# Router logits of the FFN computed expert-major with the router weights stationary, then transposed back per token tile

A Trainium2 kernel in raw Bass, reviewed for correctness before it was run.

## The reference

~~~python
import numpy as np
import jax
import jax.numpy as jnp
def _softmax(x, axis=-1):
    return jax.nn.softmax(x, axis=axis)
def _gelu(x):
    return jax.nn.gelu(x, approximate=True)
def _silu(x):
    return jax.nn.silu(x)
def _sigmoid(x):
    return jax.nn.sigmoid(x)
def _layernorm(x, axis=-1, eps=1e-05):
    m = jnp.mean(x, axis=axis, keepdims=True)
    v = jnp.var(x, axis=axis, keepdims=True)
    return (x - m) / jnp.sqrt(v + eps)
def _scatter_add(tgt, idx, src, axis=0):
    return tgt.at[idx].add(src)
def _segment_sum(src, seg, n):
    return jax.ops.segment_sum(src, seg, n)
kernel_name = 'mk_gps_d1_gnn_r8_33d41a'
def setup_inputs(seed: int=0):
    np.random.seed(seed)
    _w = jnp.asarray
    def _rec_inputs():
        import jax
        import jax.numpy as jnp
        _gk = jax.random.key(seed)
        x = -0.0003713 + 1 * jax.random.normal(jax.random.fold_in(_gk, 1), (6250, 256), jnp.float32)
        src = jax.random.randint(jax.random.fold_in(_gk, 2), (100000,), 0, 6250, jnp.int32)
        dst = jax.random.randint(jax.random.fold_in(_gk, 3), (100000,), 0, 6250, jnp.int32)
        _o = jnp.argsort(dst, stable=True)
        src = src[_o]
        dst = dst[_o]
        return (x, src, dst)
    x, src, dst = _rec_inputs()
    def _L0_gnn_setup():
        import jax, jax.numpy as jnp
        import numpy as np
        N = 6250
        E = 100000
        DIN = 256
        DOUT = 256
        key = jax.random.key(seed)
        k1, k2, k3, k4 = jax.random.split(key, 4)
        x = jax.random.normal(k1, (N, DIN), dtype=jnp.float32)
        src = jax.random.randint(k2, (E,), 0, N, dtype=jnp.int32)
        dst = jax.random.randint(k3, (E,), 0, N, dtype=jnp.int32)
        edge_index = jnp.stack([src, dst])
        gain = 1.414
        limit = gain * np.sqrt(6.0 / (DIN + DOUT))
        W = jax.random.uniform(k4, (DIN, DOUT), dtype=jnp.float32, minval=-limit, maxval=limit)
        return {'x': x, 'W': W, 'edge_index': edge_index}
    _L0_gnn_all = _L0_gnn_setup()
    _L0_gnn_in = {k: v for k, v in _L0_gnn_all.items() if k in ('W',)}
    del _L0_gnn_all
    def _L0_mix_setup():
        import jax, jax.numpy as jnp
        import numpy as np
        D_MODEL = 256
        NUM_HEADS = 8
        DEPTH = D_MODEL // NUM_HEADS
        B, L = (32, 512)
        def _feature_map(x):
            return jax.nn.elu(x) + 1.0
        key = jax.random.key(seed)
        ks = jax.random.split(key, 9)
        sc = 1.0 / np.sqrt(D_MODEL)
        return {'x': jax.random.normal(ks[0], (B, L, D_MODEL), dtype=jnp.float32), 'wq': jax.random.normal(ks[1], (D_MODEL, D_MODEL), dtype=jnp.float32) * sc, 'bq': jnp.zeros((D_MODEL,), dtype=jnp.float32), 'wk': jax.random.normal(ks[2], (D_MODEL, D_MODEL), dtype=jnp.float32) * sc, 'bk': jnp.zeros((D_MODEL,), dtype=jnp.float32), 'wv': jax.random.normal(ks[3], (D_MODEL, D_MODEL), dtype=jnp.float32) * sc, 'bv': jnp.zeros((D_MODEL,), dtype=jnp.float32), 'wo': jax.random.normal(ks[4], (D_MODEL, D_MODEL), dtype=jnp.float32) * sc, 'bo': jnp.zeros((D_MODEL,), dtype=jnp.float32)}
    _L0_mix_all = _L0_mix_setup()
    _L0_mix_in = {k: v for k, v in _L0_mix_all.items() if k in ('wq', 'bq', 'wk', 'bk', 'wv', 'bv', 'wo', 'bo')}
    del _L0_mix_all
    def _L0_ffn_setup():
        import jax, jax.numpy as jnp
        import numpy as np
        TOP_K = 2
        LN_EPS = 1e-05
        key = jax.random.key(seed)
        ks = jax.random.split(key, 8)
        B, S, D, E, H = (16, 1024, 256, 8, 1024)
        x = jax.random.normal(ks[0], (B, S, D), dtype=jnp.float32)
        Wr = jax.random.normal(ks[1], (D, E), dtype=jnp.float32) * 0.1
        br = jnp.zeros((E,), dtype=jnp.float32)
        ln_g = jnp.ones((E, D), dtype=jnp.float32)
        ln_b = jnp.zeros((E, D), dtype=jnp.float32)
        W1 = jax.random.normal(ks[2], (E, D, H), dtype=jnp.float32) * (1.0 / np.sqrt(D))
        b1 = jnp.zeros((E, H), dtype=jnp.float32)
        W2 = jax.random.normal(ks[3], (E, H, D), dtype=jnp.float32) * (1.0 / np.sqrt(H))
        b2 = jnp.zeros((E, D), dtype=jnp.float32)
        return {'x': x, 'Wr': Wr, 'br': br, 'ln_g': ln_g, 'ln_b': ln_b, 'W1': W1, 'b1': b1, 'W2': W2, 'b2': b2}
    _L0_ffn_all = _L0_ffn_setup()
    _L0_ffn_in = {k: v for k, v in _L0_ffn_all.items() if k in ('Wr', 'br', 'ln_g', 'ln_b', 'W1', 'b1', 'W2', 'b2')}
    del _L0_ffn_all
    return {'x': x, 'src': src, 'dst': dst, 'L0_gnn_W': _L0_gnn_in['W'], 'L0_mix_wq': _L0_mix_in['wq'], 'L0_mix_bq': _L0_mix_in['bq'], 'L0_mix_wk': _L0_mix_in['wk'], 'L0_mix_bk': _L0_mix_in['bk'], 'L0_mix_wv': _L0_mix_in['wv'], 'L0_mix_bv': _L0_mix_in['bv'], 'L0_mix_wo': _L0_mix_in['wo'], 'L0_mix_bo': _L0_mix_in['bo'], 'L0_ffn_Wr': _L0_ffn_in['Wr'], 'L0_ffn_br': _L0_ffn_in['br'], 'L0_ffn_ln_g': _L0_ffn_in['ln_g'], 'L0_ffn_ln_b': _L0_ffn_in['ln_b'], 'L0_ffn_W1': _L0_ffn_in['W1'], 'L0_ffn_b1': _L0_ffn_in['b1'], 'L0_ffn_W2': _L0_ffn_in['W2'], 'L0_ffn_b2': _L0_ffn_in['b2']}
def reference(x, src, dst, L0_gnn_W, L0_mix_wq, L0_mix_bq, L0_mix_wk, L0_mix_bk, L0_mix_wv, L0_mix_bv, L0_mix_wo, L0_mix_bo, L0_ffn_Wr, L0_ffn_br, L0_ffn_ln_g, L0_ffn_ln_b, L0_ffn_W1, L0_ffn_b1, L0_ffn_W2, L0_ffn_b2):
    import jax
    import jax.numpy as jnp
    def _L0_gnn_ref(x, W, edge_index):
        import jax, jax.numpy as jnp
        import numpy as np
        N = 6250
        E = 100000
        DIN = 256
        DOUT = 256
        h = x @ W
        n = h.shape[0]
        src, dst = (edge_index[0], edge_index[1])
        mask = (src != dst).astype(h.dtype)
        loops = jnp.arange(n, dtype=src.dtype)
        fsrc = jnp.concatenate([src, loops])
        fdst = jnp.concatenate([dst, loops])
        w_cnt = jnp.concatenate([mask, jnp.ones(n, h.dtype)])
        deg = jax.ops.segment_sum(w_cnt, fdst, num_segments=n)
        dinv = jnp.where(deg > 0, jax.lax.rsqrt(deg), 0.0)
        edge_weight = dinv[fsrc] * dinv[fdst] * w_cnt
        out = jax.ops.segment_sum(edge_weight[:, None] * h[fdst], fsrc, num_segments=n)
        return out
    def _L0_mix_ref(x, wq, bq, wk, bk, wv, bv, wo, bo):
        import jax, jax.numpy as jnp
        import numpy as np
        D_MODEL = 256
        NUM_HEADS = 8
        DEPTH = D_MODEL // NUM_HEADS
        B, L = (32, 512)
        def _feature_map(x):
            return jax.nn.elu(x) + 1.0
        b, l, _ = x.shape
        q = (x @ wq + bq).reshape(b, l, NUM_HEADS, DEPTH)
        k = (x @ wk + bk).reshape(b, l, NUM_HEADS, DEPTH)
        v = (x @ wv + bv).reshape(b, l, NUM_HEADS, DEPTH)
        q = _feature_map(q)
        k = _feature_map(k)
        kv = jnp.einsum('blhd,blhe->bhde', k, v)
        k_sum = jnp.sum(k, axis=1)
        qkv = jnp.einsum('blhd,bhde->blhe', q, kv)
        normalizer = jnp.einsum('blhd,bhd->blh', q, k_sum) + 1e-06
        out = qkv / normalizer[..., None]
        out = out.reshape(b, l, D_MODEL)
        return out @ wo + bo
    def _L0_ffn_ref(x, Wr, br, ln_g, ln_b, W1, b1, W2, b2):
        import jax, jax.numpy as jnp
        import numpy as np
        TOP_K = 2
        LN_EPS = 1e-05
        B, S, D = x.shape
        N = B * S
        xt = x.reshape(N, D)
        logits = xt @ Wr + br
        probs = jax.nn.softmax(logits, axis=-1)
        top_p, top_idx = jax.lax.top_k(probs, TOP_K)
        weights = top_p / top_p.sum(axis=-1, keepdims=True)
        mu = xt.mean(axis=-1, keepdims=True)
        var = ((xt - mu) ** 2).mean(axis=-1, keepdims=True)
        xn = (xt - mu) * jax.lax.rsqrt(var + LN_EPS)
        xe = xn[None, :, :] * ln_g[:, None, :] + ln_b[:, None, :]
        h = jax.nn.gelu(jnp.einsum('end,edh->enh', xe, W1) + b1[:, None, :], approximate=False)
        y = jnp.einsum('enh,ehd->end', h, W2) + b2[:, None, :]
        y_tok = jnp.transpose(y, (1, 0, 2))
        sel = jnp.take_along_axis(y_tok, top_idx[:, :, None], axis=1)
        out = (weights[:, :, None] * sel).sum(axis=1)
        return out.reshape(B, S, D)
    edge_index = jnp.stack([src, dst])
    xn = _layernorm(x, axis=-1)
    x = x + _L0_gnn_ref(xn, L0_gnn_W, edge_index) + _L0_mix_ref(xn[None], L0_mix_wq, L0_mix_bq, L0_mix_wk, L0_mix_bk, L0_mix_wv, L0_mix_bv, L0_mix_wo, L0_mix_bo)[0]
    x = x + _L0_ffn_ref(_layernorm(x, axis=-1)[None], L0_ffn_Wr, L0_ffn_br, L0_ffn_ln_g, L0_ffn_ln_b, L0_ffn_W1, L0_ffn_b1, L0_ffn_W2, L0_ffn_b2)[0]
    return x
_drawn_inputs = setup_inputs
def setup_inputs(seed=0):
    import zlib
    import numpy as np
    out = dict(_drawn_inputs(seed))
    spreads = {'L0_mix_bq': (0.0, 0.8),
     'L0_mix_bk': (0.0, 0.8),
     'L0_mix_bv': (0.0, 0.1),
     'L0_mix_bo': (0.0, 0.1),
     'L0_ffn_br': (0.0, 0.1),
     'L0_ffn_ln_g': (1.0, 0.2),
     'L0_ffn_ln_b': (0.0, 0.1),
     'L0_ffn_b1': (0.0, 0.1),
     'L0_ffn_b2': (0.0, 0.1)}
    factors = {'L0_mix_wq': 3.548}
    for name, (base, spread) in spreads.items():
        noise = np.random.default_rng([zlib.crc32(name.encode()), seed]).standard_normal(out[name].shape)
        drawn = base * np.exp(spread * noise) if base else spread * noise
        out[name] = jnp.asarray(drawn.astype(out[name].dtype))
    for name, factor in factors.items():
        out[name] = (out[name] * factor).astype(out[name].dtype)
    return out
~~~

## The kernel before

This version passed the check below.

Parts that the change does not touch are left out, as marked.

~~~python
import concourse.bass as bass
from concourse import mybir
from contextlib import ExitStack
F32, BF16, I32, I16 = mybir.dt.float32, mybir.dt.bfloat16, mybir.dt.int32, mybir.dt.int16
ALU = mybir.AluOpType
ACT = mybir.ActivationFunctionType
AX = mybir.AxisListType
P = 128
N_NODES = 6250
D = 256
KD = D // P
NT = -(-N_NODES // P)
LAST = N_NODES - (NT - 1) * P
N_EDGES = 100000
DEPTH = 32
LN_EPS = 1e-5
EC = 784
FULL = N_EDGES // P
REST = N_EDGES - FULL * P
TPARTS, TPART = 7, NT // 7
HB = EC // NT
GT = 2
GN = GT * P
NGR = -(-NT // GT)
NBK = NGR + 1
ROW = 4
SORTN = 864
GSTEPS = 9
NG = SORTN // (8 * GSTEPS)
GV = 8 * GSTEPS
GR = GV // ROW
RPC = P // ROW
CODE = 13
MASK = (1 << 2 * CODE) - 1
FLAG = 0x40000000
PAD = NGR * GN
UNROLL = 4
BATCHES = 4
NROWS = SORTN // ROW
ROWS_MAX = (N_EDGES + (ROW - 1) * NGR * P) // ROW
CHUNKS_MAX = (ROWS_MAX + (RPC - 1) * NGR) // RPC
STEPS = -(-CHUNKS_MAX // (BATCHES * UNROLL))
CHUNKS = STEPS * BATCHES * UNROLL
CG = 8
CPAD = CG * P
E = 8
TOPK = 2
H = 1024
KH = H // P
ST = (N_NODES * TOPK - E) // P + E
SLOTS = ST * P
LGROUPS = [range(a, b) for a, b in zip((0, 6, 16, 32), (6, 16, 32, NT))]
NPAIR = (NT + 1) // 2
PICKS = TOPK * NT
PC = 14
assert EC % NT == 0 and SORTN % (8 * GSTEPS) == 0 and NT % 4 == 1 and ST % 2 == 1
CT_DVE = 14
HG = 4
# ... lines 59 to 89 left out
def gps_layer(nc, x, src, dst, src_rest, dst_rest, gnn_w, wq, bq, wkv, bkv, wo, bo,
              wr, br, ln_gT, ln_bT, w1, b1, w2, b2, out):
    ctx = ExitStack()
    with ctx:
        def sb(name, words, dt=F32):
            return ctx.enter_context(nc.sbuf_tensor(name, [P, words], dt))
        def sem(name):
            return ctx.enter_context(nc.semaphore(name))
        def dram(name, shape, dt):
            return nc.dram_tensor(name, shape, dt, kind="Internal").ap()
# ... lines 100 to 108 left out
        ACC = sb("ACC", (NT + 1) * D)
        CONST = sb("CONST", 4 * P)
        SMALL = sb("SMALL", 27 * 50)
        BIG = sb("BIG", 5650)
# ... lines 113 to 117 left out
        def grid(area, at, a, b, dt=F32):
            return piece(area, at, a * b, dt).rearrange("p (a b) -> p a b", b=b)
        ident, iota, tri, ones = (CONST[:, k * P:(k + 1) * P] for k in range(4))
        acc = grid(ACC, 0, NT + 1, D)
        def small(k, n=NT, dt=F32):
# ... lines 123 to 157 left out
        workI = piece(BIG, 4098, SORTN, I32)
        sorted_g, sorted_i = piece(BIG, 4962, GV), piece(BIG, 4962, GV, I32)
        stage_raw = [piece(BIG, 5034 + GV * s, GV, I32) for s in range(2)]
        row_at = [piece(BIG, 5178 + GR * s, GR, I32) for s in range(2)]
        row_all = piece(BIG, 5214, NROWS, I32)
        NF = SORTN - EC
        fill, fill_flat, fillI = grid(BIG, 5430, NGR, ROW - 1), piece(BIG, 5430, NF), piece(BIG, 5510, NF, I32)
        chunk_g = BIG[0:CG, 5440:5440 + P]
        chunk_w = BIG[0:CG, 5568:5568 + P // UNROLL]
        chunk_wI = BIG[0:CG, 5600:5600 + P // UNROLL].bitcast(I32)
        head_mask, wo_s = piece(W1A, S1, P), grid(W1A, S1 + P, KD, D)
        NH = P // DEPTH
        kv_ext = grid(W1A, S1 + 640, KD, P + NH)
        ksum = piece(W1A, S1 + 1152, KD)
        q_neg, q_exp, q_relu = (piece(W1A, S1 + 1200 + 256 * k, D) for k in range(3))
        mixed, mixedT = piece(W1A, S1 + 1968, D), grid(W1A, S1 + 2224, KD, P)
        q_den = piece(W1A, S1 + 2480, KD * NH)
        raw, dst_f, dst_u = piece(BIG, 0, CPAD, I32), piece(BIG, 1024, CPAD), piece(BIG, 2048, CPAD, I32)
        raw3 = grid(BIG, 0, CG, P, I32)
        src_u, lo_f = piece(BIG, 4098, CPAD, I32), piece(W2A, S2 + 2 * CHUNKS, CPAD)
        G = [grid(BIG, UNROLL * D * s, UNROLL, D) for s in range(BATCHES)]
        dst_T, lo_neg = piece(W2A, S2, CHUNKS, I32), piece(W2A, S2 + CHUNKS, CHUNKS)
        OH = [grid(area, at, UNROLL, GN) for area, at in ((BIG, 4098), (W2A, S2 + 2 * CHUNKS))]
        group_row = W2A[0:1, S2 + 2976:S2 + 2976 + CPAD // UNROLL].bitcast(I32)
        iota2 = piece(W2A, S2 + 3232, GN)
        NE = NT * E
        R0 = KD * H * 4 + E * D
        logits, pick0, pick1, both, tmp, rank, totals, runs = (grid(W1A, R0 + NE * k, NT, E) for k in range(8))
        xs2 = [grid(BIG, 512 * s, 2, D) for s in range(4)]
        x2T = [grid(BIG, 2048 + 512 * s, 2 * KD, P) for s in range(4)]
        wr_s, br_s = grid(BIG, 5448, KD, E), piece(BIG, 5464, E)
        stats2 = grid(BIG, 5150, NT, 6)
        expert_m8 = grid(BIG, 4192, NT, E)
        exp_tot, exp_tiles, exp_base, slot_e, exp_i = (piece(BIG, 4592 + 16 * k, E) for k in range(5))
        expI = piece(BIG, 4680, E, I32)
        pc_digits = grid(BIG, 0, P, PC, BF16)
        pc_at = [grid(BIG, 896 * (1 + s), P, PC, BF16) for s in range(2)]
        pc_tile = [grid(BIG, 2688 + 736 * s, ST, PC, BF16) for s in range(2)]
        pc_tokens = [grid(W1A, R0 + 8 * NE + 1472 * s, 2 * ST, PC, BF16) for s in range(2)]
        slotI, digitI = piece(BIG, 4900, PICKS, I32), piece(BIG, 5000, PICKS, I32)
        slot_at, slot_tile, pick_col = (piece(BIG, 5100 + 50 * k, PICKS, BF16) for k in range(3))
        row_1, dump_row, dump_pick = piece(BIG, 5250, 1), piece(BIG, 5251, 1), piece(BIG, 5252, 1)
        zero_row = BIG[0:1, 5260:5260 + ST].bitcast(BF16)
        row_f, tok_f, unused, unused_at, pick_f = (piece(BIG, 1600 + 110 * k, ST) for k in range(5))
        gates_T = BIG[0:NT, 5376:5376 + TOPK * P]
        slot_token, slot_row, slot_pick = piece(SMALL, 700, ST, I32), piece(SMALL, 0, ST, I32), piece(SMALL, 490, ST, I32)
        slot_eI = piece(BIG, 4690, 1, I32)
        b1_s = piece(SMALL, 600, E * KH)
        w1_buf = [grid(W1A, KD * H * s, KD, H) for s in range(4)]
        b2_all = piece(W1A, KD * H * 4, E * D)
        x_in = [piece(area, at + 256 * s, D) for area, at in ((BIG, 0), (SMALL, 820)) for s in range(2)]
        x_inT = [grid(BIG, 512 + 256 * s, KD, P) for s in range(2)]
        hidT = [grid(BIG, 3072 + H * s, KH, P) for s in range(2)]
        y_out = [piece(BIG, 5120, D), piece(BIG, 5376, D)]
        y_plain, slot_gate = piece(BIG, 1024, D), piece(BIG, 1280, ST)
        expert_row = tri[0:1, 0:P].bitcast(I32)
        B = [ctx.enter_context(nc.psum_tensor(f"B{k}", [P, 512], F32)) for k in range(8)]
        tk_v, tk_a, tk_t, tk_g, tk_s = (sem(n) for n in ("tk_v", "tk_a", "tk_t", "tk_g", "tk_s"))
        dve_steps, act_steps, pool_steps = sem("dve_steps"), sem("act_steps"), sem("pool_steps")
        consts_ready = sem("consts_ready")
        pads_set = sem("pads_set")
        edges_in, x_in_s, weights_in = sem("edges_in"), sem("x_in"), sem("weights_in")
        cleared_edges = sem("cleared_edges")
        group_of_ready, signs_ready = sem("group_of_ready"), sem("signs_ready")
        offsets_ready, rows_ready = sem("offsets_ready"), sem("rows_ready")
        bias3_in, bias3_ready = sem("bias3_in"), sem("bias3_ready")
        counts_ready, prefix_ready = sem("counts_ready"), sem("prefix_ready")
        cgroup_ready, cgroup_T, cgroup_row, cgroup_out = sem("cgroup_ready"), sem("cgroup_T"), sem("cgroup_row"), sem("cgroup_out")
        group_row_in = sem("group_row_in")
        bn_done = sem("bn_done")
        oh_ready, oh_free = sem("oh_ready"), sem("oh_free")
        std_in, std_out = sem("std_in"), sem("std_out")
        norm_ready = sem("norm_ready")
        xn_ready, t_ready, xnT_ready = sem("xn_ready"), sem("t_ready"), sem("xnT_ready")
        kv_ready, hq_ready, kvfm_ready, kv_done, proj_out = (
            sem("kv_ready"), sem("hq_ready"), sem("kvfm_ready"), sem("kv_done"), sem("proj_out"))
        sums_done = sem("sums_done")
        stage_ready, scat = sem("stage_ready"), [sem("scat0"), sem("scat1")]
        table_ready, table_out = sem("table_ready"), sem("table_out")
        wo_in, kvbd_ready = sem("wo_in"), sem("kvbd_ready")
        q_terms, q_ps, q_mixed, q_mixedT_ps, q_mixedT, q_out, q_added = (
            sem("q_terms"), sem("q_ps"), sem("q_mixed"), sem("q_mixedT_ps"), sem("q_mixedT"), sem("q_out"), sem("q_added"))
        raw_in, unpacked, unp_T, unp_out, dst_known = sem("raw_in"), sem("unpacked"), sem("unp_T"), sem("unp_out"), sem("dst_known")
        gath, onehot_ready, seg, added = (
            [[sem(f"gath{s}_{k}") for k in range(UNROLL // 2)] for s in range(BATCHES)], sem("onehot_ready"), sem("seg"), sem("added"))
        w1_in, w2_in, lnb_in, b2_in = [sem(f"w1_in{s}") for s in range(4)], sem("w2_in"), sem("lnb_in"), sem("b2_in")
        router_in, norm2_ready = sem("router_in"), sem("norm2_ready")
        x2T_ps, x2T_ready, logit_ps = sem("x2T_ps"), sem("x2T_ready"), sem("logit_ps")
        res_ready, pc_rows = sem("res_ready"), sem("pc_rows")
        pick_ready, gap_ready, gap_exp, ranks_ps, places_ready = (
            sem("pick_ready"), sem("gap_ready"), sem("gap_exp"), sem("ranks_ps"), sem("places_ready"))
        slot_e_ready, slot_e_out, slot_e_in = sem("slot_e_ready"), sem("slot_e_out"), sem("slot_e_in")
        xs_ready, xs_out = sem("xs_ready"), [sem(f"xs_out{s}") for s in range(4)]
        pc_ready, pc_used, tokens_ps, slots_ready, zero_ready = sem("pc_ready"), sem("pc_used"), sem("tokens_ps"), sem("slots_ready"), sem("zero_ready")
        gates_ready, gates_T_ps, gates_T_ready, gates_out = sem("gates_ready"), sem("gates_T_ps"), sem("gates_T_ready"), sem("gates_out")
        rows_known, gate_in, sums_set = sem("rows_known"), [sem(f"gate_in{s}") for s in range(4)], sem("sums_set")
        xs_in, xsT_ps, xsT_ready = [sem(f"xs_in{s}") for s in range(4)], sem("xsT_ps"), sem("xsT_ready")
        hid_ps, hid_ready = sem("hid_ps"), sem("hid_ready")
        y_ps, y_free, y_ready, y_sent = sem("y_ps"), sem("y_free"), sem("y_ready"), [sem("y_sent0"), sem("y_sent1")]
        o_sent = sem("o_sent")
        block = ctx.enter_context(nc.Block())
        @block.sync
        def _(sp):
            sp.dma_start(srcI[:, 0:FULL], src).then_inc(edges_in, 16)
            sp.dma_start(dstI[:, 0:FULL], dst).then_inc(edges_in, 16)
            sp.wait_ge(pads_set, 1)
            with nc.allow_non_contiguous_dma(reason="one edge per partition"):
                sp.dma_start(srcI[0:REST, FULL:FULL + 1], src_rest).then_inc(edges_in, 16)
                sp.dma_start(dstI[0:REST, FULL:FULL + 1], dst_rest).then_inc(edges_in, 16)
            sp.dma_start(bias_in3[:, 0:2 * D], bkv.to_broadcast([3, 2 * D])).then_inc(bias3_in, 16)
            sp.dma_start(bias_in3[:, 2 * D:3 * D], bo.to_broadcast([3, D])).then_inc(bias3_in, 16)
            sp.dma_start(xr[:, 0:NT - 1, :], x[0:(NT - 1) * P, :].rearrange("(t p) d -> p t d", p=P)).then_inc(x_in_s, 16)
            sp.dma_start(xr[0:LAST, NT - 1, :], x[(NT - 1) * P:N_NODES, :]).then_inc(x_in_s, 16)
            sp.dma_start(wkv_s, wkv.rearrange("(k p) n -> p k n", p=P)).then_inc(weights_in, 16)
            sp.dma_start(gw_s, gnn_w.rearrange("(k p) n -> p k n", p=P)).then_inc(weights_in, 16)
            sp.dma_start(wq_s, wq.rearrange("(k p) n -> p k n", p=P)).then_inc(weights_in, 16)
            sp.dma_start(bqc, bq).then_inc(weights_in, 16)
            sp.wait_ge(consts_ready, 1)
            sp.dma_start(edge_rows.rearrange("(p a) r -> p (a r)", p=P).rearrange("p (m z) -> p m z", z=D),
                         zeros.bitcast(I32).rearrange("p (m z) -> p m z", m=1).to_broadcast([P, CPAD * P // P // D, D])
                         ).then_inc(cleared_edges, 16)
# ... lines 279 to 293 left out
            sp.dma_start(group_row, chunk_groups.rearrange("(o n) -> o n", o=1)).then_inc(group_row_in, 16)
            sp.dma_start(wr_s, wr.rearrange("(k p) e -> p k e", p=P)).then_inc(router_in, 16)
            sp.dma_start(br_s, br.to_broadcast([P, E])).then_inc(router_in, 16)
            sp.wait_ge(q_added, NT)
# ... lines 298 to 302 left out
            sp.wait_ge(added, BATCHES * STEPS * UNROLL)
            for j in range(NPAIR):
                n = min(2, NT - 2 * j)
                sp.wait_ge(xs_ready, 2 * j + n)
                sp.dma_start(token_x[2 * j * P:(2 * j + n) * P, :].rearrange("(t p) d -> p t d", p=P), xs2[j % 4][:, 0:n, :]
# ... lines 308 to 339 left out
        def _(pool):
# ... lines 341 to 343 left out
            pool.sem_inc(consts_ready, 1)
            ch.add(pool.memset(ident, 0.0))
            ch.add(pool.memset(tri, 1.0))
            ch.add(pool.memset(ones, 1.0))
# ... lines 348 to 351 left out
            ch.sync()
            ch.add(pool.affine_select(out=ident, in_=ident, compare_op=ALU.not_equal, fill=1.0, base=0,
                                      pattern=[[-1, P]], channel_multiplier=1))
            ch.add(pool.affine_select(out=tri, in_=tri, compare_op=ALU.is_gt, fill=0.0, base=0,
# ... lines 356 to 400 left out
            for s in range(4):
                pool.wait_ge(xs_out[s], 16 * ((NPAIR + 3 - s) // 4))
            def gather_x(t):
                if t >= 4:
# ... lines 405 to 432 left out
        def _(dve):
# ... lines 434 to 625 left out
            def unpacked_half(k):
                dve.wait_ge(unp_T, k + 1)
                n = min(512, CHUNKS - 512 * (k % 2))
                to = (dst_T, lo_neg)[k // 2][:, 512 * (k % 2):512 * (k % 2) + n]
                ch.add(dve.tensor_copy(to, B[k][:, 0:n]) if k < 2 else ts(to, B[k][:, 0:n], -1.0, ALU.mult))
# ... lines 631 to 721 left out
            ch.link(dve.tensor_copy(expert_m8, slot_e.unsqueeze(1).to_broadcast(full)))
            dve.wait_ge(logit_ps, NT)
            dve.wait_ge(router_in, 32)
            ch.link(tt(logits, B[4][:, 0:NE].rearrange("p (t e) -> p t e", e=E), unscale.unsqueeze(2).to_broadcast(full), ALU.mult))
# ... lines 726 to 728 left out
            for k, (top, pick) in enumerate(((best, pick0), (second, pick1))):
                ch.link(dve.tensor_reduce(top, logits, axis=AX.X, op=ALU.max))
                ch.link(tt(tmp, logits, top.unsqueeze(2).to_broadcast(full), ALU.is_equal))
                ch.link(tt(tmp, tmp, expert_m8, ALU.mult))
                ch.link(dve.tensor_reduce(which, tmp, axis=AX.X, op=ALU.min))
                ch.link(tt(pick, expert_m8, which.unsqueeze(2).to_broadcast(full), ALU.is_equal))
                if k == 0:
# ... lines 736 to 776 left out
            for s in range(4):
                dve.wait_ge(xs_out[s], 16 * ((NPAIR + 3 - s) // 4))
            ch.add(dve.tensor_copy(pick_col, iota[:, 0:PICKS]))
            ch.add(ts(row_1, pcol, 1.0, ALU.add))
# ... lines 781 to 866 left out
        def _(act):
            ch = Chain(act, act_steps)
            def cp(o, i, fn=ACT.Copy, **kw):
                return nc.scalar.activation(o, i, fn, **kw)
            act.wait_ge(group_of_ready, 1)
            for k in range(NGR - CT_DVE + 1):
                cp(sign_scratch[k % 2], group_of, ACT.Sign, bias=sign_bias[:, k:k + 1], accum_out=signs[:, k:k + 1])
                if k:
                    act.drain()
            act.sem_inc(signs_ready, 1)
            act.wait_ge(std_in, 1)
            cp(col[12][:, 0:NT], col[10][:, 0:NT], ACT.Sqrt).then_inc(std_out, 1)
            act.wait_ge(norm_ready, 1)
            act.wait_ge(weights_in, 64)
            def normalize(t, s):
                when(act, tk_a, t_ready, t - 1)
                xt = xr[:, bass.ds(t, 1), :].rearrange("p o d -> p (o d)")
                cp(xn[s], xt, ACT.Identity, scale=rstd[:, bass.ds(t, 1)], bias=nmr[:, bass.ds(t, 1)]).then_inc(xn_ready, 1)
            def transposed(t, s):
                when(act, tk_a, t_ready, t + 1)
                when(act, tk_a, hq_ready, t - 1)
                cp(xnT[s], B[0][:, s * D:(s + 1) * D].rearrange("p (g n) -> p g n", g=KD)).then_inc(xnT_ready, 1)
            def keys_values(t):
                when(act, tk_a, kv_ready, t + 1)
                when(act, tk_a, kv_done, t)
                cp(ka, B[1][:, 0:D], ACT.Relu, scale=-1.0)
                cp(kc, B[1][:, 0:D], ACT.Relu)
                act.drain()
                cp(kb, ka, ACT.Exp, scale=-1.0)
                m = mask[:, bass.ds(t, 1)]
                cp(vbuf[:, :, 0:P], B[1][:, D:2 * D].rearrange("p (g n) -> p g n", g=KD), scale=m)
                cp(vbuf[:, 0, P:P + 1], m)
                cp(vbuf[:, 1, P:P + 1], m)
                act.drain()
                act.sem_inc(kvfm_ready, 1)
            def features_queries(t):
                when(act, tk_a, hq_ready, t + 1)
                cp(acc[:, bass.ds(t, 1), :].rearrange("p o d -> p (o d)"), B[2][:, 0:D])
                for g in range(KD):
                    last = cp(q_all[:, g, bass.ds(t * P, P)], B[2][:, D + g * P:D + (g + 1) * P], ACT.Identity,
                              bias=bqc[:, g:g + 1])
                last.then_inc(proj_out, 1)
# ... lines 909 to 922 left out
            act.wait_ge(std_in, 2)
            cp(col[12][:, 0:NT], col[9][:, 0:NT], ACT.Sqrt).then_inc(std_out, 1)
            act.wait_ge(wo_in, 16)
            def query_terms(t, part):
                qt = q_all[:, :, bass.ds(t * P, P)]
                g3 = lambda a: a.rearrange("p (g n) -> p g n", g=KD)
                if part == 0:
                    when(act, tk_a, q_ps, t)
                    cp(g3(q_neg), qt, ACT.Relu, scale=-1.0)
                elif part == 1:
                    cp(g3(q_relu), qt, ACT.Relu)
                else:
                    act.drain()
                    cp(q_exp, q_neg, ACT.Exp, scale=-1.0).then_inc(q_terms, 1)
            def transposed_mix(t):
                when(act, tk_a, q_mixedT_ps, t + 1)
                when(act, tk_a, q_out, t)
                cp(mixedT, B[4][:, 0:D].rearrange("p (g n) -> p g n", g=KD)).then_inc(q_mixedT, 1)
            def onehots(n, h):
                when(act, tk_a, seg, (n - 1) * UNROLL)
                for u in range(UNROLL):
                    cp(OH[h % 2][:, u, :], iota2, ACT.Abs, bias=lo_neg[:, bass.ds(n * UNROLL + u, 1)])
                act.drain()
                cp(OH[h % 2], OH[h % 2], ACT.Relu, scale=-1.0, bias=ones[:, 0:1]).then_inc(onehot_ready, 1)
            def index_step(i):
                for h in range(BATCHES):
                    if h == 3 and (not isinstance(i, int) or i > 0):
                        transposed_mix(i - 1)
                    if h < 3 and (not isinstance(i, int) or i < NT):
                        query_terms(i, h)
                    onehots(i * BATCHES + h, h)
            act.wait_ge(unp_out, 1)
            index_step(0)
            with act.Fori(1, NT) as i:
                index_step(i)
            index_step(NT)
            with act.Fori(NT + 1, STEPS) as i:
                for h in range(BATCHES):
                    onehots(i * BATCHES + h, h)
            def transposed_x2(j):
                n = min(2, NT - 2 * j)
                act.wait_ge(x2T_ps, j + 1)
                if j >= 4:
                    act.wait_ge(logit_ps, 2 * (j - 4) + 2)
                cp(x2T[j % 4][:, 0:n * KD, :], B[j % 4][:, 0:n * D].rearrange("p (g n) -> p g n", n=P)).then_inc(x2T_ready, 1)
            def roots(k):
                part = slice(LGROUPS[k].start, LGROUPS[k].stop)
                act.wait_ge(std_in, k + 3)
                cp(stat_root[:, :, part], stat_in[:, :, part], ACT.Sqrt).then_inc(std_out, 1)
            roots(0)
            for k, g in enumerate(LGROUPS):
                act.wait_ge(norm2_ready, k + 1)
                for t in g:
                    j = t // 2
                    if t % 2 == 0 and j >= 4:
                        act.wait_ge(x2T_ps, j - 3)
                        act.wait_ge(xs_out[j % 4], 16 * (j // 4))
                    cp(xs2[j % 4][:, t % 2, :], acc[:, t, :], ACT.Identity, scale=rstd2[:, t:t + 1], bias=nmr2[:, t:t + 1]
                       ).then_inc(xs_ready, 1)
                    if t % 2 == 1 and t >= 3:
                        transposed_x2(t // 2 - 1)
                    if t == g.stop - 3 and k + 1 < len(LGROUPS):
                        roots(k + 1)
            transposed_x2(NPAIR - 2)
            transposed_x2(NPAIR - 1)
            for t in range(NT):
                last = cp(acc[:, t, :], acc[:, t, :], scale=dinv[:, t:t + 1])
            last.then_inc(res_ready, 1)
            act.wait_ge(gap_ready, 1)
            cp(gate1, col[11][:, 0:NT], ACT.Exp).then_inc(gap_exp, 1)
            for g in range(PICKS // PC):
                act.wait_ge(pc_ready, 2 * g + 1)
                if g >= 2:
                    act.wait_ge(pc_used, g - 1)
                cp(pc_tokens[g % 2][:, ST:2 * ST, :], pc_tile[g % 2], scale=row_1).then_inc(pc_rows, 1)
            act.wait_ge(lnb_in, 48)
            act.wait_ge(slot_e_in, 16)
            def expert(t, s):
                e = nc.scalar.value_load(expert_row[0:1, bass.ds(t, 1)], min_val=0, max_val=E - 1)
                when(act, tk_a, hid_ps, t + 1)
                when(act, tk_a, y_ps, t - 1)
                for c in range(KH):
                    last = cp(hidT[s][:, c, :], B[2 * s + c // 4][:, c % 4 * P:(c % 4 + 1) * P], ACT.Gelu,
                              bias=b1_s[:, bass.ds(e * KH + c, 1)])
                last.then_inc(hid_ready, 1)
            for t in range(4):
                expert(t, t % 2)
            with act.Fori(1, ST // 4 - 1) as i:
                for s in range(4):
                    expert(i * 4 + s, s % 2)
            for t in range(ST - 5, ST):
                expert(t, t % 2)
        @block.tensor
        def _(pe):
            mm = nc.tensor.matmul
            pe.wait_ge(consts_ready, 2)
            pe.wait_ge(counts_ready, 1)
            mm(B[6][:, 0:NBK], tri, col[2][:, 0:NBK], start=True, stop=True)
            mm(B[6][:, 64:64 + NBK], ones, col[2][:, 0:NBK], start=True, stop=True).then_inc(prefix_ready, 1)
            pe.wait_ge(bias3_ready, 1)
            pe.wait_ge(weights_in, 64)
            zb = zeros.bitcast(BF16)
            mm(B[3][:, 0:P + 1], zeros[:, 0:P], zeros[:, 0:P + 1], start=True, stop=False)
            mm(B[4][:, 0:P + 1], zeros[:, 0:P], zeros[:, 0:P + 1], start=True, stop=False)
            mm(B[5][:, 0:NT], zb[:, 0:P], zb[:, 0:NT], start=True, stop=False)
            def transpose_x(t, s):
                when(pe, tk_t, xn_ready, t + 1)
                when(pe, tk_t, xnT_ready, t - 1)
                for k in range(KD):
                    last = nc.tensor.transpose(B[0][:, s * D + k * P:s * D + (k + 1) * P], xn[s][:, k * P:(k + 1) * P], ident)
                last.then_inc(t_ready, 1)
            def keys_values(t, s):
                when(pe, tk_t, xnT_ready, t + 1)
                when(pe, tk_t, kvfm_ready, t)
                mm(B[1][:, :], ones_b, bias3[:, 0:2 * D], start=True, stop=False)
                for k in range(KD):
                    last = mm(B[1][:, :], xnT[s][:, k, :], wkv_s[:, k, :], start=False, stop=k == KD - 1)
                last.then_inc(kv_ready, 1)
            def features_queries(t, s):
                when(pe, tk_t, proj_out, t)
                for k in range(KD):
                    mm(B[2][:, 0:D], xnT[s][:, k, :], gw_s[:, k, :], start=k == 0, stop=k == KD - 1)
                for g in range(KD):
                    for k in range(KD):
                        last = mm(B[2][:, D + g * P:D + (g + 1) * P], wq_s[:, k, g * P:(g + 1) * P], xnT[s][:, k, :],
                                  start=k == 0, stop=k == KD - 1)
                last.then_inc(hq_ready, 1)
            def sum_kv(t):
                when(pe, tk_t, kvfm_ready, t + 1)
                for g in range(KD):
                    for kk in (kb, kc):
                        last = mm(B[3 + g][:, 0:P + 1], kk[:, g * P:(g + 1) * P], vbuf[:, g, :], start=False, stop=False)
                last.then_inc(kv_done, 1)
            def project(t, s):
# ... lines 1057 to 1063 left out
            def histogram(t, s):
                when(pe, tk_t, oh_ready, t + 1)
                for b in range(HB):
                    last = mm(B[5][:, 0:NT], oh_lo[s][:, :, b], oh_hi[s][:, :, b], start=False, stop=False)
                last.then_inc(oh_free, 1)
            transpose_x(0, 0)
# ... lines 1070 to 1075 left out
            for t in range(NT - HG, NT):
                histogram(t, t % 2)
            mm(B[3][:, 0:P + 1], zeros[:, 0:P], zeros[:, 0:P + 1], start=False, stop=True)
            mm(B[4][:, 0:P + 1], zeros[:, 0:P], zeros[:, 0:P + 1], start=False, stop=True)
            mm(B[5][:, 0:NT], zb[:, 0:P], zb[:, 0:NT], start=False, stop=True).then_inc(sums_done, 1)
            pe.wait_ge(cgroup_ready, 1)
            nc.tensor.transpose(B[6][0:CG, 128:256], col[10][:, 0:CG], ident).then_inc(cgroup_T, 1)
            for k in range(4):
                pe.wait_ge(unpacked, k // 2 + 1)
                f = (dst_f, lo_f)[k // 2]
                for j in range(4):
                    c = (k % 2) * 4 + j
                    last = nc.tensor.transpose(B[k][:, j * P:(j + 1) * P], f[:, c * P:(c + 1) * P], ident)
                last.then_inc(unp_T, 1)
            pe.wait_ge(unp_out, 1)
            pe.wait_ge(kvbd_ready, 1)
            pe.wait_ge(wo_in, 16)
            def query_products(t):
                when(pe, tk_t, q_terms, t + 1)
                for g in range(KD):
                    for k, term in enumerate((q_exp, q_relu)):
                        last = mm(B[5][:, g * D:g * D + P + NH], term[:, g * P:(g + 1) * P], kv_ext[:, g, :],
                                  start=k == 0, stop=k == 1)
                last.then_inc(q_ps, 1)
            def transpose_mix(t):
                when(pe, tk_t, q_mixed, t + 1)
                for g in range(KD):
                    last = nc.tensor.transpose(B[4][:, g * P:(g + 1) * P], mixed[:, g * P:(g + 1) * P], ident)
                last.then_inc(q_mixedT_ps, 1)
            def mix_out(t):
                when(pe, tk_t, q_mixedT, t + 1)
                when(pe, tk_t, q_added, t)
                mm(B[7][:, 0:D], ones_b, bias3[:, 2 * D:3 * D], start=True, stop=False)
                mm(B[7][:, 0:D], ident, xr[:, bass.ds(t, 1), :].rearrange("p o d -> p (o d)"), start=False, stop=False)
                for g in range(KD):
                    last = mm(B[7][:, 0:D], mixedT[:, g, :], wo_s[:, g, :], start=False, stop=g == KD - 1)
                last.then_inc(q_out, 1)
            def sum_chunks(n, h):
                when(pe, tk_t, onehot_ready, n + 1)
                for u in range(UNROLL):
# ... lines 1116 to 1118 left out
                    for k in range(GT):
                        last = mm(B[u][:, k * D:(k + 1) * D], OH[h % 2][:, u, k * P:(k + 1) * P], G[h][:, u, :],
                                  start=True, stop=True)
                    last.then_inc(seg, 1)
            def sum_step(i):
                attend = not isinstance(i, int) or i < NT
                sum_chunks(i * BATCHES, 0)
                if attend:
                    query_products(i)
                sum_chunks(i * BATCHES + 1, 1)
                if not isinstance(i, int) or i > 0:
                    mix_out(i - 1)
                sum_chunks(i * BATCHES + 2, 2)
                if attend:
                    transpose_mix(i)
                sum_chunks(i * BATCHES + 3, 3)
            sum_step(0)
            with pe.Fori(1, NT) as i:
                sum_step(i)
            sum_step(NT)
            with pe.Fori(NT + 1, STEPS) as i:
                for h in range(BATCHES):
                    sum_chunks(i * BATCHES + h, h)
            pe.wait_ge(router_in, 32)
            def transpose_x2(j):
                n = min(2, NT - 2 * j)
                pe.wait_ge(xs_ready, 2 * j + n)
                if j >= 4:
                    pe.wait_ge(x2T_ready, j - 3)
                for k in range(n * KD):
                    last = nc.tensor.transpose(B[j % 4][:, k * P:(k + 1) * P], xs2[j % 4][:, k // KD, k % KD * P:(k % KD + 1) * P], ident)
                last.then_inc(x2T_ps, 1)
            def router_product(j):
                pe.wait_ge(x2T_ready, j + 1)
                for t in range(2 * j, min(2 * j + 2, NT)):
                    for k in range(KD):
                        last = mm(B[4][:, t * E:(t + 1) * E], x2T[j % 4][:, t % 2 * KD + k, :], wr_s[:, k, :],
                                  start=k == 0, stop=k == KD - 1)
                    last.then_inc(logit_ps, 1)
            transpose_x2(0)
            for j in range(NPAIR):
                if j + 1 < NPAIR:
                    transpose_x2(j + 1)
                router_product(j)
            pe.wait_ge(pick_ready, 1)
            flat = both.rearrange("p t e -> p (t e)")
            mm(B[2][:, 0:NE], tri, flat, start=True, stop=True)
            mm(B[3][:, 0:NE], ones, flat, start=True, stop=True).then_inc(ranks_ps, 1)
            pe.wait_ge(zero_ready, 1)
            mm(B[5][:, 0:2 * ST], zero_row[:, 0:P], zero_row[:, 0:2 * ST], start=True, stop=False)
            for g in range(PICKS // PC):
                pe.wait_ge(pc_ready, 2 * g + 2)
                pe.wait_ge(pc_rows, g + 1)
                for c in range(PC):
                    last = mm(B[5][:, 0:2 * ST], pc_at[g % 2][:, :, c], pc_tokens[g % 2][:, :, c], start=False, stop=False)
                last.then_inc(pc_used, 1)
            mm(B[5][:, 0:2 * ST], zero_row[:, 0:P], zero_row[:, 0:2 * ST], start=False, stop=True).then_inc(tokens_ps, 1)
            pe.wait_ge(gates_ready, 1)
            for c, gate in enumerate((gate0, gate1)):
                last = nc.tensor.transpose(B[6][0:NT, c * P:(c + 1) * P], gate, ident)
            last.then_inc(gates_T_ps, 1)
            pe.wait_ge(slot_e_in, 16)
            pe.wait_ge(w2_in, 16)
            def expert_of(t):
                return nc.tensor.value_load(expert_row[0:1, bass.ds(t, 1)], min_val=0, max_val=E - 1)
            def inputs(t, s):
                when(pe, tk_t, xs_in[s], (t - s) * 4 + 16)
                when(pe, tk_t, xsT_ready, t - 1)
                for k in range(KD):
                    last = nc.tensor.transpose(B[6][:, s % 2 * D + k * P:s % 2 * D + (k + 1) * P],
                                               x_in[s][:, k * P:(k + 1) * P], ident)
                last.then_inc(xsT_ps, 1)
            def first_product(t, s4):
                s = s4 % 2
                when(pe, tk_t, xsT_ready, t + 1)
                when(pe, tk_t, w1_in[s4], (t - s4) * 4 + 16)
                when(pe, tk_t, hid_ready, t - 1)
                for c in range(KH):
                    for k in range(KD):
                        last = mm(B[2 * s + c // 4][:, c % 4 * P:(c % 4 + 1) * P], w1_buf[s4][:, k, c * P:(c + 1) * P],
                                  x_inT[s][:, k, :], start=k == 0, stop=k == KD - 1)
                last.then_inc(hid_ps, 1)
            def second_product(t, s):
# ... lines 1202 to 1204 left out
                for k in range(KH):
                    last = mm(B[7][:, 0:D], hidT[s][:, k, :], W2A[:, bass.ds(e * (KH * D) + k * D, D)],
                              start=k == 0, stop=k == KH - 1)
                last.then_inc(y_ps, 1)
# ... lines 1209 to 1224 left out
def kernel(x, src, dst, L0_gnn_W, L0_mix_wq, L0_mix_bq, L0_mix_wk, L0_mix_bk, L0_mix_wv, L0_mix_bv, L0_mix_wo,
# ... lines 1226 to 1243 left out
    args = [nc.dram_tensor(k, a.shape, mybir.dt.from_np(a.dtype), kind="ExternalInput").ap() for k, a in arrays.items()]
    out = nc.dram_tensor("out_dram", (N_NODES, D), F32, kind="ExternalOutput").ap()
# ... lines 1246 to 1249 left out
~~~

## The change

The router product now keeps the small `wr_s` matrix stationary and streams both token tiles of a pair through it. Each pair takes two matmuls with an `[E, n*P]` result in `B[5]`, instead of one narrow product per tile with `x2T` as the weights. ACT copies that result into one of two `logits_T` buffers in BIG. PE then transposes each tile back into its eight columns of `B[4]`, so the later DVE code still finds the logits token-major. Two new semaphores, `logitT_ps` and `logitT_ready`, pipeline the stages one pair apart.

~~~diff
--- before.py
+++ after.py
@@ -186,8 +186,9 @@
         xs2 = [grid(BIG, 512 * s, 2, D) for s in range(4)]
         x2T = [grid(BIG, 2048 + 512 * s, 2 * KD, P) for s in range(4)]
         wr_s, br_s = grid(BIG, 5448, KD, E), piece(BIG, 5464, E)
         stats2 = grid(BIG, 5150, NT, 6)
+        logits_T = [BIG[0:E, 4592 + D * k:4592 + D * (k + 1)] for k in range(2)]
         expert_m8 = grid(BIG, 4192, NT, E)
         exp_tot, exp_tiles, exp_base, slot_e, exp_i = (piece(BIG, 4592 + 16 * k, E) for k in range(5))
         expI = piece(BIG, 4680, E, I32)
         pc_digits = grid(BIG, 0, P, PC, BF16)
@@ -242,8 +243,9 @@
             [[sem(f"gath{s}_{k}") for k in range(UNROLL // 2)] for s in range(BATCHES)], sem("onehot_ready"), sem("seg"), sem("added"))
         w1_in, w2_in, lnb_in, b2_in = [sem(f"w1_in{s}") for s in range(4)], sem("w2_in"), sem("lnb_in"), sem("b2_in")
         router_in, norm2_ready = sem("router_in"), sem("norm2_ready")
         x2T_ps, x2T_ready, logit_ps = sem("x2T_ps"), sem("x2T_ready"), sem("logit_ps")
+        logitT_ps, logitT_ready = sem("logitT_ps"), sem("logitT_ready")
         res_ready, pc_rows = sem("res_ready"), sem("pc_rows")
         pick_ready, gap_ready, gap_exp, ranks_ps, places_ready = (
             sem("pick_ready"), sem("gap_ready"), sem("gap_exp"), sem("ranks_ps"), sem("places_ready"))
         slot_e_ready, slot_e_out, slot_e_in = sem("slot_e_ready"), sem("slot_e_out"), sem("slot_e_in")
@@ -962,10 +964,16 @@
             def transposed_x2(j):
                 n = min(2, NT - 2 * j)
                 act.wait_ge(x2T_ps, j + 1)
                 if j >= 4:
-                    act.wait_ge(logit_ps, 2 * (j - 4) + 2)
+                    act.wait_ge(logitT_ps, j - 3)
                 cp(x2T[j % 4][:, 0:n * KD, :], B[j % 4][:, 0:n * D].rearrange("p (g n) -> p g n", n=P)).then_inc(x2T_ready, 1)
+            def transposed_logits(j):
+                n = min(2, NT - 2 * j)
+                act.wait_ge(logitT_ps, j + 1)
+                if j >= 2:
+                    act.wait_ge(logit_ps, 2 * (j - 2) + 2)
+                cp(logits_T[j % 2][:, 0:n * P], B[5][0:E, j % 2 * D:j % 2 * D + n * P]).then_inc(logitT_ready, 1)
             def roots(k):
                 part = slice(LGROUPS[k].start, LGROUPS[k].stop)
                 act.wait_ge(std_in, k + 3)
                 cp(stat_root[:, :, part], stat_in[:, :, part], ACT.Sqrt).then_inc(std_out, 1)
@@ -980,12 +988,17 @@
                     cp(xs2[j % 4][:, t % 2, :], acc[:, t, :], ACT.Identity, scale=rstd2[:, t:t + 1], bias=nmr2[:, t:t + 1]
                        ).then_inc(xs_ready, 1)
                     if t % 2 == 1 and t >= 3:
                         transposed_x2(t // 2 - 1)
+                        if t >= 5:
+                            transposed_logits(t // 2 - 2)
                     if t == g.stop - 3 and k + 1 < len(LGROUPS):
                         roots(k + 1)
             transposed_x2(NPAIR - 2)
+            transposed_logits(NPAIR - 3)
             transposed_x2(NPAIR - 1)
+            transposed_logits(NPAIR - 2)
+            transposed_logits(NPAIR - 1)
             for t in range(NT):
                 last = cp(acc[:, t, :], acc[:, t, :], scale=dinv[:, t:t + 1])
             last.then_inc(res_ready, 1)
             act.wait_ge(gap_ready, 1)
@@ -1148,19 +1161,29 @@
                 for k in range(n * KD):
                     last = nc.tensor.transpose(B[j % 4][:, k * P:(k + 1) * P], xs2[j % 4][:, k // KD, k % KD * P:(k % KD + 1) * P], ident)
                 last.then_inc(x2T_ps, 1)
             def router_product(j):
+                n = min(2, NT - 2 * j)
                 pe.wait_ge(x2T_ready, j + 1)
+                if j >= 2:
+                    pe.wait_ge(logitT_ready, j - 1)
+                for k in range(KD):
+                    last = mm(B[5][0:E, j % 2 * D:j % 2 * D + n * P], wr_s[:, k, :], x2T[j % 4][:, k:n * KD:KD, :],
+                              start=k == 0, stop=k == KD - 1)
+                last.then_inc(logitT_ps, 1)
+            def token_logits(j):
+                pe.wait_ge(logitT_ready, j + 1)
                 for t in range(2 * j, min(2 * j + 2, NT)):
-                    for k in range(KD):
-                        last = mm(B[4][:, t * E:(t + 1) * E], x2T[j % 4][:, t % 2 * KD + k, :], wr_s[:, k, :],
-                                  start=k == 0, stop=k == KD - 1)
-                    last.then_inc(logit_ps, 1)
+                    nc.tensor.transpose(B[4][:, t * E:(t + 1) * E], logits_T[j % 2][:, t % 2 * P:(t % 2 + 1) * P], ident[0:E, 0:E]
+                                        ).then_inc(logit_ps, 1)
             transpose_x2(0)
             for j in range(NPAIR):
                 if j + 1 < NPAIR:
                     transpose_x2(j + 1)
                 router_product(j)
+                if j > 0:
+                    token_logits(j - 1)
+            token_logits(NPAIR - 1)
             pe.wait_ge(pick_ready, 1)
             flat = both.rearrange("p t e -> p (t e)")
             mm(B[2][:, 0:NE], tri, flat, start=True, stop=True)
             mm(B[3][:, 0:NE], ones, flat, start=True, stop=True).then_inc(ranks_ps, 1)
~~~

## The check

The check is the build for the chip, then a run in the instruction-level simulator with its race detector on. The run must end, and the outputs must be finite and agree with the reference within bounds. The ways it can end:

A. it passes
B. a data race: two accesses to the same memory (SBUF, PSUM or DRAM) that nothing orders, a PSUM bank conflict among them
C. a semaphore race: a wait that different increments can meet, or an increment or clear that is not ordered with a wait and can change what the wait sees
D. deadlock or hang: instructions wait on each other for ever, whether the build finds the cycle, the simulator stops, or the run times out
E. NaN or inf turns up in an output or on the way
F. wrong values: finite, but they differ from the reference by more than the check allows
G. a read of memory that was never written or still holds another tile's data, or an access out of bounds
H. the build refuses the kernel: no space, an operand or instruction that the hardware rules do not allow, or a check of the builder such as low-precision accumulation
I. the chip stops the program with an error

## The review, before the run

**Least trusted: the placement of `logits_T` in BIG.**
- `BIG[0:E, 4592 + D * k:...]` covers columns 4592–4847 (k=0) and 4848–5103 (k=1) on partitions 0–7.
- The next definitions put `exp_tot, exp_tiles, exp_base, slot_e, exp_i` at `4592 + 16 * k`. So `slot_e` is columns 4640–4647 on all partitions, inside `logits_T[0]`.
- Sharing with the expert totals would be harmless if all of them were touched only after the logits are consumed. `slot_e` is used earlier.
- DVE runs `ch.link(dve.tensor_copy(expert_m8, slot_e.unsqueeze(1).to_broadcast(full)))` and only then `dve.wait_ge(logit_ps, NT)`.

**What orders that read against ACT?**
- ACT first writes `logits_T[0]` at t=5, needing `norm2_ready` 1, `std_in` 4 (for `roots(1)` at t=3) and PE progress.
- The DVE copy comes after every `norm2_ready` increment, since the logits it waits for next depend on them.
- The latest visible ACT-to-DVE edge before it is the `std_out` of `roots(3)`, issued at t=29 after `transposed_logits(12)`.
- Pairs 14, 16, … 24 then write `logits_T[0]` with waits on `logitT_ps` and `logit_ps` only. Neither involves the DVE copy.
- If `slot_e` is written just before the copy, that DVE write also races with ACT's writes and PE's transpose reads of columns 48–55 of the even tile.
- If `slot_e` is written earlier, the logits overwrite it on partitions 0–7, and the read still races. It cannot be written before the aggregation ends, because `OH[0]` occupies BIG 4098–5121.
- Damage would land in `expert_m8` on eight partitions or in a few router logits. An unordered access on the same bytes is what the detector reports first.

**Second suspicion: `B[5]` halves.**
- `router_product(j)` starts when `x2T_ready` reaches j+1. ACT's next instruction may then be `transposed_logits(j-1)`, reading the other half of the same bank on partitions 0–7.
- The Trainium skill's PSUM page says disjoint columns of one bank and quadrant still collide.
- The accepted code has apparently similar half-bank sharing in `B[0]` (`transpose_x`) and `B[6]` (`inputs`), so the checker may tolerate it. If it does not, the letter is the same.

**Checked and safe**
- `B[5]` half reuse: `logitT_ready >= j-1` means copy j-2 is finished.
- `logits_T` reuse by ACT and PE: `logit_ps >= 2*(j-2)+2` means both transposes of pair j-2 are finished.
- `x2T` reuse: `logitT_ps >= j-3` means product j-4 has finished.
- Counts: `logitT_ps` and `logitT_ready` reach NPAIR=25. `logit_ps` reaches 49 because the last pair has n=1. Each new semaphore has one incrementing engine.
- ACT drain: the loop ends with `transposed_logits(21)` at t=47, and the tail supplies 22, 23 and 24.
- Deadlock: ACT at t=2m+1 needs product m-2. That needs `xs_ready` 2m and `x2T_ready` m-1, both already given. No cycle.
- Later `B[5]` use: PE has waited for all 25 ACT copies before the token-table matmuls.
- Earlier `B[5]` use: the attention products are consumed before the final norms.
- Indexing: `x2T[:, k:n*KD:KD, :]` picks k and k+2, matching `t % 2 * KD + k`. Output width is at most 256 fp32.
- Accumulation: `start` on k=0 clears the bank's bits, but the other half's sum is complete and its data stays.
- The transpose back uses `ident[0:E, 0:E]` with shapes [8,128] to [128,8].
- `slotI` and `digitI`, two of the other late BIG residents, overlap `logits_T[1]`. They belong to placement after the picks, behind `logit_ps`.
- `expert_m8` ends at 4584 and `stats2` starts at 5150. Neither overlaps.
- The three-dimensional moving operand is new here, a small build risk.

A 4%, B 85%, C 1%, D 1%, E 1%, F 5%, G 1%, H 2%, I 0%.

Forecast: B

## The result

The version failed with a data race.

~~~text
PsumBankConflict: PSUM bank conflict (core 0): Activation READ(B5) and the earlier PE WRITE(B5) both use PSUM bank 5, partitions 0-31, and nothing orders them: the earlier instruction is PE instruction #3810 and engine Activation is only synchronized with PE instructions through #3804. Two engines may not access one 2048-byte PSUM bank within the same 32-partition quadrant at the same time, reads included and whether or not their bytes overlap (here partitions 0-7 on PE and 0-7 on Activation): the bank is one single-ported RAM per partition and the hardware does not arbitrate. On trn2 the NEFF runs to completion and NRT reports TRAINIUM_NC_ERROR_TYPE_PSUM_COLLISION (NRT_EXEC_COMPLETED_WITH_ERR, code 1004), a colliding read can return corrupted data and a colliding Activation or DVE write is mostly dropped; measured for every pairing of a PE write, an Activation read or write and a DVE read or write in one block, clean across quadrants and across banks. Order the two with a semaphore wait, or put them on different banks. (neuron-cc's scheduler fences such pairs, in a pass concourse does not run; Tile serializes the accesses to each PSUM bank.)
Prior Instruction I-11132 :  PE Matmult out=[dt.float32@B5_set+256:[[512, 8], [1, 256]]] in=[dt.float32@BIG_set+2688:[[5650, 128], [256, 2], [1, 128]], dt.float32@BIG_set+5456:[[5650, 128], [1, 8]]] start_tensor_calc=False stop_tensor_calc=True tile_size=(128, 32) tile_position=(0, 0)  update:S[logitT_ps]++1
Current Instruction I-9068 : ACT Activation wait:S[logitT_ps]>=1 out=[dt.float32@BIG_set+4592:[[5650, 8], [1, 256]]] in=[dt.float32@B5_set:[[512, 8], [1, 256]], 0, 1, 0] func=ActivationFunctionType.Copy  update:S[logitT_ready]++1
~~~

## The repair

A later version passed the same check. Against the failing version:

~~~diff
--- before.py
+++ after.py
@@ -181,19 +181,19 @@
         group_row = W2A[0:1, S2 + 2976:S2 + 2976 + CPAD // UNROLL].bitcast(I32)
         iota2 = piece(W2A, S2 + 3232, GN)
         NE = NT * E
         R0 = KD * H * 4 + E * D
         logits, pick0, pick1, both, tmp, rank, totals, runs = (grid(W1A, R0 + NE * k, NT, E) for k in range(8))
         xs2 = [grid(BIG, 512 * s, 2, D) for s in range(4)]
         x2T = [grid(BIG, 2048 + 512 * s, 2 * KD, P) for s in range(4)]
         wr_s, br_s = grid(BIG, 5448, KD, E), piece(BIG, 5464, E)
         stats2 = grid(BIG, 5150, NT, 6)
-        logits_T = [BIG[0:E, 4592 + D * k:4592 + D * (k + 1)] for k in range(2)]
+        logits_T = [W1A[0:E, R0 + 8 * NE + D * k:R0 + 8 * NE + D * (k + 1)] for k in range(2)]
         expert_m8 = grid(BIG, 4192, NT, E)
         exp_tot, exp_tiles, exp_base, slot_e, exp_i = (piece(BIG, 4592 + 16 * k, E) for k in range(5))
         expI = piece(BIG, 4680, E, I32)
         pc_digits = grid(BIG, 0, P, PC, BF16)
         pc_at = [grid(BIG, 896 * (1 + s), P, PC, BF16) for s in range(2)]
         pc_tile = [grid(BIG, 2688 + 736 * s, ST, PC, BF16) for s in range(2)]
         pc_tokens = [grid(W1A, R0 + 8 * NE + 1472 * s, 2 * ST, PC, BF16) for s in range(2)]
         slotI, digitI = piece(BIG, 4900, PICKS, I32), piece(BIG, 5000, PICKS, I32)
         slot_at, slot_tile, pick_col = (piece(BIG, 5100 + 50 * k, PICKS, BF16) for k in range(3))
@@ -966,19 +966,19 @@
                 act.wait_ge(x2T_ps, j + 1)
                 if j >= 4:
                     act.wait_ge(logitT_ps, j - 3)
                 cp(x2T[j % 4][:, 0:n * KD, :], B[j % 4][:, 0:n * D].rearrange("p (g n) -> p g n", n=P)).then_inc(x2T_ready, 1)
             def transposed_logits(j):
                 n = min(2, NT - 2 * j)
                 act.wait_ge(logitT_ps, j + 1)
                 if j >= 2:
                     act.wait_ge(logit_ps, 2 * (j - 2) + 2)
-                cp(logits_T[j % 2][:, 0:n * P], B[5][0:E, j % 2 * D:j % 2 * D + n * P]).then_inc(logitT_ready, 1)
+                cp(logits_T[j % 2][:, 0:n * P], B[5 + j % 2][0:E, 0:n * P]).then_inc(logitT_ready, 1)
             def roots(k):
                 part = slice(LGROUPS[k].start, LGROUPS[k].stop)
                 act.wait_ge(std_in, k + 3)
                 cp(stat_root[:, :, part], stat_in[:, :, part], ACT.Sqrt).then_inc(std_out, 1)
             roots(0)
             for k, g in enumerate(LGROUPS):
                 act.wait_ge(norm2_ready, k + 1)
                 for t in g:
                     j = t // 2
@@ -1161,19 +1161,19 @@
                 for k in range(n * KD):
                     last = nc.tensor.transpose(B[j % 4][:, k * P:(k + 1) * P], xs2[j % 4][:, k // KD, k % KD * P:(k % KD + 1) * P], ident)
                 last.then_inc(x2T_ps, 1)
             def router_product(j):
                 n = min(2, NT - 2 * j)
                 pe.wait_ge(x2T_ready, j + 1)
                 if j >= 2:
                     pe.wait_ge(logitT_ready, j - 1)
                 for k in range(KD):
-                    last = mm(B[5][0:E, j % 2 * D:j % 2 * D + n * P], wr_s[:, k, :], x2T[j % 4][:, k:n * KD:KD, :],
+                    last = mm(B[5 + j % 2][0:E, 0:n * P], wr_s[:, k, :], x2T[j % 4][:, k:n * KD:KD, :],
                               start=k == 0, stop=k == KD - 1)
                 last.then_inc(logitT_ps, 1)
             def token_logits(j):
                 pe.wait_ge(logitT_ready, j + 1)
                 for t in range(2 * j, min(2 * j + 2, NT)):
                     nc.tensor.transpose(B[4][:, t * E:(t + 1) * E], logits_T[j % 2][:, t % 2 * P:(t % 2 + 1) * P], ident[0:E, 0:E]
                                         ).then_inc(logit_ps, 1)
             transpose_x2(0)
             for j in range(NPAIR):
~~~

## Which parts matter

Each of these was run through the same check:

- only the part of the repair at lines 190 to 190 (from `logits_T = [BIG[0:E, 4592 + D * k:4592 + D * (k + 1)] for k in range(2`) of the failing version: failed with a data race, as before
- only the part of the repair at lines 975 to 975 (from `cp(logits_T[j % 2][:, 0:n * P], B[5][0:E, j % 2 * D:j % 2 * D + n * P]`) of the failing version: failed with a data race, as before
- only the part of the repair at lines 1170 to 1170 (from `last = mm(B[5][0:E, j % 2 * D:j % 2 * D + n * P], wr_s[:, k, :], x2T[j`) of the failing version: read memory that it had not written, or went out of bounds ("RuntimeError: Attempt to read data for psum tensor B5 (id: 6) accessed memory that's partially uninitialized")
- the repair without its part at lines 190 to 190 (from `logits_T = [BIG[0:E, 4592 + D * k:4592 + D * (k + 1)] for k in range(2`) of the failing version: failed with a data race ("RaceCondition: Single-core race (core 0) / WRITE(BIG) without proper synchronization with prior op READ(BIG) which is PE instruction #3907, but this WRITE is only synchronized with PE instructions through #3898. / Prior Instruction I-11289 :  PE Matmult wait:S[logitT_ready]>=13 out=[dt.float32@B4_set+192:[[512, 128], [1, 8]]] in=[dt.float32@CONST_set:[[512, 8], [1, 8]], dt.float32@BIG_set+4592:[[5650, 8], [1, 128]]] start_tensor_calc=True stop_tensor_calc=True is_transpose=True tile_size=(32, 128) tile_position=(0, 0)  update:S[logit_ps]++1")
- the repair without its part at lines 975 to 975 (from `cp(logits_T[j % 2][:, 0:n * P], B[5][0:E, j % 2 * D:j % 2 * D + n * P]`) of the failing version: read memory that it had not written, or went out of bounds ("RuntimeError: Attempt to read data for psum tensor B5 (id: 6) accessed memory that's partially uninitialized")
- the repair without its part at lines 1170 to 1170 (from `last = mm(B[5][0:E, j % 2 * D:j % 2 * D + n * P], wr_s[:, k, :], x2T[j`) of the failing version: failed with a data race, as before

## Why

**The reported fault: one bank, two halves.** `router_product(j)` writes `B[5][0:E, j % 2 * D:j % 2 * D + n * P]`, and `transposed_logits(j)` reads the same slice. The buffers alternate between halves of bank 5, on partitions 0-7.

The operands in the message fix the trips. The PE matmul reads `BIG_set+2688`, which is `x2T[1]` (2560) plus 128. It writes `B5_set+256`, so it is the k=1 matmul of `router_product(1)`. The ACT read starts at `B5_set+0` and waits for `logitT_ps>=1`, so it is `transposed_logits(0)`.

At t=5 ACT issues `transposed_x2(1)` and then `transposed_logits(0)`. The first raises `x2T_ready` to 2, which is all that `router_product(1)` needs, because its `logitT_ready` wait starts at j=2. ACT's copy waits only for product 0. Nothing orders product 1 against that copy.

The numbers agree. After product 0 PE runs four transposes for `transpose_x2(2)` and two matmuls for product 1, which is six instructions, from #3804 to #3810. Later trips have the same gap: `pe.wait_ge(logitT_ready, j - 1)` covers copy j-2, while copy j-1 may be reading the bank.

**The second fault: columns of BIG.** `logits_T` starts at BIG 4592, where `exp_tot` to `exp_i`, including `slot_e`, also live. With only the banks repaired, the run failed on a WRITE(BIG) against PE #3907. That read takes `BIG_set+4592`, writes `B4_set+192` and waits for `logitT_ready>=13`: t=24, the first transpose of `token_logits(12)`.

From product 1 each round adds eight PE instructions: two token transposes, four `transpose_x2` transposes and two matmuls. Product 12 therefore ends at 3810 + 88 = #3898, and t=24 is #3907. The writer is ordered exactly through product 12.

That fits a DVE write placed after the `std_out` of `roots(3)`, which ACT issues right after `transposed_logits(12)`. ACT's own next write of `logits_T[0]`, for pair 14, is excluded: it waits for `logit_ps` 26, which covers t=24. The writing instruction is not printed, so its engine and the piece it writes are inferred.

**The repair.**
- Lines 975 and 1170 move producer and consumer together to `B[5 + j % 2]`. Product j now uses the other bank from copy j-1, and copy j-2 in its own bank is complete by the existing wait. This cures the conflict; no wait had to be added.
- Line 190 moves `logits_T` to W1A at `R0 + 8 * NE`, clear of the expert pieces. That area is shared with `pc_tokens[0]`, and the full repair passed there.

**What the runs of parts decide.** All three lines are needed.
- Line 190 alone, or with 975, leaves the products in bank 5, and the run fails with the data race as before. Line 975 alone does the same.
- Line 1170 without 975 puts product 1 in bank 6 while ACT still reads columns 256-511 of bank 5. The tool finds that read partly uninitialised. This fits the attention products in `B[5]`, which wrote only 132 columns (`P + NH`) from column 256.
- Lines 975 and 1170 without 190 expose the BIG race.

The evidence does not settle which later instruction writes over `logits_T`, nor whether the failing version's numbers would have come out wrong.

## On a chip

The bank conflict would be real on a chip whenever the two instructions' accesses to the bank overlap in time: the Trainium skill's page on PSUM says a PE write and a ScalarE read in one bank and quadrant raise `PSUM_COLLISION` even at disjoint columns, with status 1004, and that colliding readers mostly get some wrong data. How often they overlap in this kernel on silicon is not shown. The BIG overlap could corrupt router logits on partitions 0-7 or the expert values, which is inferred from the code and not run on a chip.

## The review in hindsight

The review forecast B, and the runs showed a race at both places it named. The step that decided its letter was laying `logits_T` at 4592 against `exp_tot` to `exp_i` and finding no visible edge from ACT to DVE between `roots(3)` and the copy of `slot_e`. The run without line 190 fits its branch on a DVE write to `slot_e` against "PE's transpose reads of columns 48–55 of the even tile": t=24 is an even tile in `logits_T[0]`, and the writer was ordered only through product 12. The writing engine and the exact columns are not shown.

The flaw is the ranking. The message came from the bank, which the review put second because "The accepted code has apparently similar half-bank sharing in `B[0]` (`transpose_x`) and `B[6]` (`inputs`), so the checker may tolerate it." That compared waits inside helper functions, while the call order that may separate them is left out above. For example, a `keys_values(t)` call before the next transpose would wait for the copy.

The printed code was enough to put the bank first. `router_product(1)` has no `logitT_ready` wait, and `transposed_logits(0)` follows `transposed_x2(1)` on ACT, so the conflict arises at the second pair. The BIG overlap needs much later trips. The review also listed "`B[5]` half reuse" as safe, which holds for the bytes but not for the bank.

## What to carry to other kernels

When a pipeline stage is double-buffered in PSUM, put the buffers in different banks or order the fill of one half after the drain of the other with a wait: disjoint column halves of one bank still conflict when one engine fills one half while another drains the other on the same partitions. Check the wait for reuse against the copy one step back, not only against the copy of the same half. When a new buffer is placed in a shared area, list every other name on those columns and look for the edges that order its accesses with theirs, those of earlier users and those of later ones. Move producer and consumer together: here the consumer's line alone failed with the race as before, and the producer's line alone with a partly uninitialised read.
